# A change to a kernel

A Trainium2 kernel in Tile for eight cores. Each change is traced through the code before it is run; then its result is given, and at the end why.

## The inputs

From the reference program:

~~~python
kernel_name = 'mk_seq_preln_d1_jaxref_r8_2cdfed'
_drawn_inputs = setup_float32
def setup_float32(seed: int=0):
    np.random.seed(seed)
    _w = jnp.asarray
    def _L0_attn_setup():
        import jax, jax.numpy as jnp
        import numpy as np
        N_EMBD = 128
        N_HEAD = 16
        HEAD_SIZE = 64
        LN_EPS = 0.001
        key = jax.random.key(0)
        ks = jax.random.split(key, 7)
        B, S, D, H, E = (4, 256, N_EMBD, N_HEAD, HEAD_SIZE)
        x = jax.random.normal(ks[0], (B, S, D), dtype=jnp.float32)
        scale = 1.0 / np.sqrt(D)
        Wq = jax.random.normal(ks[1], (H, D, E), dtype=jnp.float32) * scale
        Wk = jax.random.normal(ks[2], (H, D, E), dtype=jnp.float32) * scale
        Wv = jax.random.normal(ks[3], (H, D, E), dtype=jnp.float32) * scale
        Wo = jax.random.normal(ks[4], (H * E, D), dtype=jnp.float32) * scale
        gamma = jnp.ones((D,), dtype=jnp.float32)
        beta = jnp.zeros((D,), dtype=jnp.float32)
        return {'x': x, 'Wq': Wq, 'Wk': Wk, 'Wv': Wv, 'Wo': Wo, 'gamma': gamma, 'beta': beta}
    _L0_attn_in = _L0_attn_setup()
    def _L0_ffn_setup():
        import jax, jax.numpy as jnp
        import numpy as np
        TOP_K = 8
        NUM_EXPERTS = 32
        HIDDEN = 128
        EXPERT_DIM = 64
        key = jax.random.key(0)
        k1, k2, k3, k4 = jax.random.split(key, 4)
        hidden_states = jax.random.normal(k1, (1, 256, HIDDEN), dtype=jnp.float32)
        gate_w = jax.random.normal(k2, (NUM_EXPERTS, HIDDEN), dtype=jnp.float32) * 0.02
        gate_up_w = jax.random.normal(k3, (NUM_EXPERTS, 2 * EXPERT_DIM, HIDDEN), dtype=jnp.float32) * 0.02
        down_w = jax.random.normal(k4, (NUM_EXPERTS, HIDDEN, EXPERT_DIM), dtype=jnp.float32) * 0.02
        return {'hidden_states': hidden_states, 'gate_w': gate_w, 'gate_up_w': gate_up_w, 'down_w': down_w}
    _L0_ffn_in = _L0_ffn_setup()
    _d = {'L0_attn_x': _L0_attn_in['x'], 'L0_attn_Wq': _L0_attn_in['Wq'], 'L0_attn_Wk': _L0_attn_in['Wk'], 'L0_attn_Wv': _L0_attn_in['Wv'], 'L0_attn_Wo': _L0_attn_in['Wo'], 'L0_attn_gamma': _L0_attn_in['gamma'], 'L0_attn_beta': _L0_attn_in['beta'], 'L0_ffn_gate_w': _L0_ffn_in['gate_w'], 'L0_ffn_gate_up_w': _L0_ffn_in['gate_up_w'], 'L0_ffn_down_w': _L0_ffn_in['down_w']}
    _x0 = _d['L0_attn_x']
    _d['L0_attn_x'] = jax.random.normal(jax.random.fold_in(jax.random.key(0), 1), (16, 512, 128), dtype=_x0.dtype)
    del _x0
    return _d
def setup_float32(seed=0):
    import zlib
    import numpy as np
    out = dict(_drawn_inputs(seed))
    spreads = {'L0_attn_gamma': (1.0, 0.2), 'L0_attn_beta': (0.0, 0.1)}
    factors = {'L0_ffn_gate_w': 8.0, 'L0_ffn_gate_up_w': 8.0, 'L0_ffn_down_w': 8.0}
    for name, (base, spread) in spreads.items():
        noise = np.random.default_rng([zlib.crc32(name.encode()), seed]).standard_normal(out[name].shape)
        drawn = base * np.exp(spread * noise) if base else spread * noise
        out[name] = jnp.asarray(drawn.astype(out[name].dtype))
    for name, factor in factors.items():
        out[name] = (out[name] * factor).astype(out[name].dtype)
    return out
def setup_inputs():
    return {k: jnp.asarray(v).astype(jnp.bfloat16) for k, v in setup_float32(0).items()}
~~~

## The kernel

This version passes the check below.

~~~python
import concourse.bass as bass
import concourse.tile as tile
from concourse import mybir
BF = mybir.dt.bfloat16
F32 = mybir.dt.float32
AF = mybir.ActivationFunctionType
ALU = mybir.AluOpType
NB = 2
NP = 8
def input_shard_spec():
    return {"L0_attn_x": (("core_a", "core_b", "hbm"), None, None)}
def kernel(tc, ins, outs):
    nc = tc.nc
    x, out = ins["L0_attn_x"], outs[0]
    wd = [nc.dram_tensor(f"wd{b}", [32, 512], BF) for b in range(NB)]
    with (
        tc.sbuf_pool(name="const", bufs=1) as cp,
        tc.sbuf_pool(name="work", bufs=2) as wk,
        tc.sbuf_pool(name="exps", bufs=3) as ep,
        tc.psum_pool(name="psA", bufs=2) as pA,
        tc.psum_pool(name="psC", bufs=2) as pC,
    ):
        x_sb = cp.tile([128, 8, 128], BF, name="x_sb")
        for b in range(NB):
            nc.sync.dma_start(x_sb[:, 4 * b : 4 * b + 4, :], x[b].rearrange("(i p) d -> p i d", p=128))
        wq = cp.tile([128, 16, 64], BF, name="wq")
        wk_ = cp.tile([128, 16, 64], BF, name="wk_")
        wv = cp.tile([128, 16, 64], BF, name="wv")
        nc.scalar.dma_start(wq[:], ins["L0_attn_Wq"].rearrange("h d e -> d h e"))
        nc.scalar.dma_start(wk_[:], ins["L0_attn_Wk"].rearrange("h d e -> d h e"))
        nc.sync.dma_start(wv[:], ins["L0_attn_Wv"].rearrange("h d e -> d h e"))
        gu_sb = cp.tile([128, 32, 128], BF, name="gu_sb")
        nc.sync.dma_start(gu_sb[:], ins["L0_ffn_gate_up_w"].rearrange("e r h -> r e h"))
        dw_sb = cp.tile([128, 32, 64], BF, name="dw_sb")
        nc.sync.dma_start(dw_sb[:], ins["L0_ffn_down_w"].rearrange("e h d -> h e d"))
        wo = cp.tile([128, 8, 128], BF, name="wo")
        nc.sync.dma_start(wo[:], ins["L0_attn_Wo"].rearrange("(k p) d -> p k d", p=128))
        gw = cp.tile([32, 128], BF, name="gw")
        nc.sync.dma_start(gw[:], ins["L0_ffn_gate_w"][:, :])
        gam = cp.tile([128, 128], BF, name="gam")
        bet = cp.tile([128, 128], BF, name="bet")
        for t_, n_ in ((gam, "L0_attn_gamma"), (bet, "L0_attn_beta")):
            a = ins[n_][:]
            nc.sync.dma_start(t_[:], bass.AP(tensor=a.tensor, offset=a.offset, ap=[[0, 128], [1, 128]]))
        ident = cp.tile([128, 128], BF, name="ident")
        nc.gpsimd.memset(ident[:], 1.0)
        nc.gpsimd.affine_select(ident[:], ident[:], pattern=[[-1, 128]], compare_op=ALU.is_equal, fill=0.0, base=0, channel_multiplier=1)
        mhalf = cp.tile([128, 4], F32, name="mhalf")
        nc.gpsimd.memset(mhalf[:], -0.5)
        v_sb = cp.tile([128, 8, 16, 65], BF, name="v_sb")
        nc.gpsimd.memset(v_sb[:, :, :, 64:65], 1.0)
        xln = cp.tile([128, 8, 128], BF, name="xln")
        xlnT = cp.tile([128, 2, 512], BF, name="xlnT")
        hT = [cp.tile([128, 8, 512], BF, name=f"hT{b}") for b in range(NB)]
        rall = cp.tile([128, NB, NP, 8], F32, name="rall")
        gT = cp.tile([128, 16, 2, 2, 64], BF, name="gT")
        dT = cp.tile([128, 16, 128], BF, name="dT")
        gwT = cp.tile([128, 32], BF, name="gwT")
        x1 = [cp.tile([128, 4, 128], F32, name=f"x1_{b}") for b in range(NB)]
        xfT = [cp.tile([128, 512], BF, name=f"xfT{b}") for b in range(NB)]
        wb = [cp.tile([128, 16, 512], BF, name=f"wb{b}") for b in range(NB)]
        mine = [cp.tile([128, 512], BF, name=f"mine{b}") for b in range(NB)]
        every = [cp.tile([128, 8, 512], BF, name=f"every{b}") for b in range(NB)]
        def layernorm(src, dst, eps):
            st = wk.tile([128, 4, 6], F32, name="st")
            mv = wk.tile([128, 4, 2], F32, name="mv")
            rs = wk.tile([128, 4], F32, name="rs")
            for i in range(4):
                nc.vector.bn_stats(st[:, i, :], src[:, i, :])
            for i in range(4):
                nc.vector.bn_aggr(mv[:, i, :], st[:, i, :])
            nc.vector.tensor_scalar(rs[:], mv[:, :, 1], eps, None, ALU.add)
            nc.gpsimd.tensor_tensor(rs[:], rs[:], mhalf[:], ALU.pow)
            for i in range(4):
                nc.vector.tensor_scalar(dst[:, i, :], src[:, i, :], mv[:, i, 0:1], rs[:, i : i + 1], ALU.subtract, ALU.mult)
        def transpose4(dst, src, evac):
            tp = pC.tile([128, 512], BF, name="tp", tag="c")
            for i in range(4):
                nc.tensor.transpose(tp[:, 128 * i : 128 * i + 128], src(i), ident[:])
            evac(dst, tp[:])
        vcopy = lambda o, i: nc.vector.tensor_copy(o, i)
        acopy = lambda o, i: nc.scalar.activation(o, i, AF.Copy)
        def ln1(b):
            layernorm(x_sb[:, 4 * b : 4 * b + 4, :], xln[:, 4 * b : 4 * b + 4, :], 1e-5)
            transpose4(xlnT[:, b, :], lambda i: xln[:, 4 * b + i, :], vcopy)
        def qk(b, hp, ev):
            t = ep.tile([128, 2, 512], BF, name="qk", tag="qk")
            for n, w in enumerate((wq, wk_)):
                ps = pC.tile([128, 512], F32, name="qk_ps", tag="c")
                nc.tensor.matmul(ps[:], w[:, 2 * hp : 2 * hp + 2, :].rearrange("p a b -> p (a b)"), xlnT[:, b, :], start=True, stop=True)
                ev[n](t[:, n, :], ps[:])
            return t
        def vproj(b, i, hh, ev):
            ps = pC.tile([128, 512], F32, name="v_ps", tag="c")
            nc.tensor.matmul(ps[:], xlnT[:, b, 128 * i : 128 * i + 128], wv[:, 8 * hh : 8 * hh + 8, :].rearrange("p a b -> p (a b)"), start=True, stop=True)
            ev(v_sb[:, 4 * b + i, 8 * hh : 8 * hh + 8, 0:64], ps[:].rearrange("p (a b) -> p a b", a=8))
        def scores(t):
            q, k = t[:, 0, :], t[:, 1, :]
            es = []
            u1 = pA.tile([128, 2, 512], F32, name="u1", tag="a")
            for h in range(2):
                r = slice(64 * h, 64 * h + 64)
                nc.tensor.matmul(u1[:, h, :], k[r, 0:128], q[r, 0:512], start=True, stop=True)
            e1 = ep.tile([128, 2, 512], BF, name="e1")
            nc.scalar.activation(e1[:], u1[:], AF.Exp, scale=0.125)
            mask(e1[:, :, 0:128], [[0, 2], [1, 128]])
            u2 = pA.tile([128, 2, 512], F32, name="u2", tag="a")
            for h in range(2):
                r = slice(64 * h, 64 * h + 64)
                nc.tensor.matmul(u2[:, h, 0:384], k[r, 128:256], q[r, 128:512], start=True, stop=True)
            for h in range(2):
                r = slice(64 * h, 64 * h + 64)
                nc.tensor.matmul(u2[:, h, 384:512], k[r, 384:512], q[r, 384:512], start=True, stop=True)
            e2 = ep.tile([128, 2, 512], BF, name="e2")
            nc.scalar.activation(e2[:], u2[:], AF.Exp, scale=0.125)
            for c in (0, 384):
                mask(e2[:, :, c : c + 128], [[0, 2], [1, 128]])
            u3 = pA.tile([128, 2, 512], F32, name="u3", tag="a")
            for h in range(2):
                r = slice(64 * h, 64 * h + 64)
                nc.tensor.matmul(u3[:, h, 0:256], k[r, 256:384], q[r, 256:512], start=True, stop=True)
            e3 = ep.tile([128, 2, 256], BF, name="e3")
            nc.scalar.activation(e3[:], u3[:, :, 0:256], AF.Exp, scale=0.125)
            mask(e3[:, :, 0:128], [[0, 2], [1, 128]])
            def blk(j, i, h):
                if j == 0:
                    return e1[:, h, 128 * i : 128 * i + 128]
                if j == 1:
                    return e2[:, h, 128 * (i - 1) : 128 * i]
                if j == 2:
                    return e3[:, h, 128 * (i - 2) : 128 * (i - 1)]
                return e2[:, h, 384:512]
            return blk
        def mask(ap, pattern):
            nc.gpsimd.affine_select(ap, ap, pattern=pattern, compare_op=ALU.is_ge, fill=0.0, base=0, channel_multiplier=-1)
        def av(b, hp, blk, pB):
            ps = pB.tile([128, 2, 512], F32, name="av", tag="b")
            for i in range(4):
                for h in range(2):
                    c = ((i % 2) * 2 + h) * 65
                    for j in range(i + 1):
                        nc.tensor.matmul(ps[:, i // 2, c : c + 65], blk(j, i, h), v_sb[:, 4 * b + j, 2 * hp + h, :], start=(j == 0), stop=(j == i))
            o = ps[:, :, 0:260].rearrange("p k (s c) -> p k s c", c=65)
            r = rall[:, b, hp, :].rearrange("p (k s) -> p k s", k=2)
            nc.vector.reciprocal(r, o[:, :, :, 64])
            ob = ep.tile([128, 4, 128], BF, name="ob")
            nc.vector.tensor_tensor(
                ob[:].rearrange("p (k i) (h e) -> p k (i h) e", k=2, h=2), o[:, :, :, 0:64], r.unsqueeze(3).to_broadcast([128, 2, 4, 64]), ALU.mult
            )
            transpose4(hT[b][:, hp, :], lambda i: ob[:, i, :], vcopy)
        def weights_prep():
            for g in range(8):
                tp = pC.tile([128, 4, 2, 64], BF, name="gtp", tag="c")
                for e in range(4):
                    nc.tensor.transpose(tp[:, e, :, :].rearrange("p a b -> p (a b)"), gu_sb[:, 4 * g + e, :], ident[:])
                for u in range(2):
                    ev = (vcopy, acopy)[u]
                    ev(gT[:, 2 * g : 2 * g + 2, u, :, :].rearrange("p a b c -> p a (b c)"), tp[:, :, u, :].rearrange("p (a b) c -> p a b c", a=2))
            for g in range(4):
                transpose4(dT[:, 4 * g : 4 * g + 4, :].rearrange("p a b -> p (a b)"), lambda i: dw_sb[:, 8 * g + 2 * i : 8 * g + 2 * i + 2, :].rearrange("p a b -> p (a b)"), (vcopy, acopy)[g % 2])
            tp = pC.tile([128, 32], BF, name="gwtp", tag="c")
            nc.tensor.transpose(tp[:], gw[:], ident[0:32, 0:32])
            vcopy(gwT[:], tp[:])
        def post(b):
            ps = pC.tile([128, 4, 128], F32, name="y_ps", tag="c")
            for i in range(4):
                for hp in range(NP):
                    nc.tensor.matmul(ps[:, i, :], hT[b][:, hp, 128 * i : 128 * i + 128], wo[:, hp, :], start=(hp == 0), stop=(hp == NP - 1))
            y = wk.tile([128, 4, 128], F32, name="y")
            nc.vector.tensor_tensor(y[:], ps[:], xln[:, 4 * b : 4 * b + 4, :], ALU.add)
            yn = wk.tile([128, 4, 128], BF, name="yn")
            layernorm(y[:], yn[:], 1e-3)
            nc.gpsimd.tensor_tensor(yn[:], yn[:], gam[:].unsqueeze(1).to_broadcast([128, 4, 128]), ALU.mult)
            t = wk.tile([128, 4, 128], F32, name="t")
            nc.gpsimd.tensor_tensor(t[:], x_sb[:, 4 * b : 4 * b + 4, :], bet[:].unsqueeze(1).to_broadcast([128, 4, 128]), ALU.add)
            nc.vector.tensor_tensor(x1[b][:], yn[:], t[:], ALU.add)
            xf = wk.tile([128, 4, 128], BF, name="xf")
            layernorm(x1[b][:], xf[:], 1e-5)
            transpose4(xfT[b][:], lambda i: xf[:, i, :], vcopy)
            lp = pC.tile([128, 4, 32], F32, name="lp", tag="c")
            for i in range(4):
                nc.tensor.matmul(lp[:, i, :], xfT[b][:, 128 * i : 128 * i + 128], gwT[:], start=True, stop=True)
            m8 = wk.tile([128, 4, 8], F32, name="m8")
            rp = wk.tile([128, 4, 32], F32, name="rp")
            for i in range(4):
                nc.vector.max(m8[:, i, :], lp[:, i, :])
            for i in range(4):
                nc.vector.match_replace(rp[:, i, :], m8[:, i, :], lp[:, i, :], -1e30)
            d = wk.tile([128, 4, 32], F32, name="d")
            nc.vector.tensor_tensor(d[:], lp[:], m8[:, :, 0:1].to_broadcast([128, 4, 32]), ALU.subtract)
            th = wk.tile([128, 4, 32], F32, name="th")
            nc.scalar.activation(th[:], d[:], AF.Tanh, scale=0.5)
            dn = wk.tile([128, 4, 32], F32, name="dn")
            nc.vector.tensor_scalar(dn[:], th[:], -1.0, 1.0, ALU.mult, ALU.add)
            nc.vector.reciprocal(dn[:], dn[:])
            ee = wk.tile([128, 4, 32], F32, name="ee")
            nc.vector.scalar_tensor_tensor(ee[:], th[:], 1.0, dn[:], ALU.add, ALU.mult)
            es = wk.tile([128, 4, 32], F32, name="es")
            nc.vector.scalar_tensor_tensor(es[:], rp[:], -1e29, ee[:], ALU.is_le, ALU.mult)
            sm = wk.tile([128, 4], F32, name="sm")
            nc.vector.tensor_reduce(sm[:], es[:], mybir.AxisListType.X, ALU.add)
            nc.vector.reciprocal(sm[:], sm[:])
            w = wk.tile([128, 4, 32], BF, name="w")
            nc.vector.tensor_tensor(w[:], es[:], sm[:].unsqueeze(2).to_broadcast([128, 4, 32]), ALU.mult)
            wtp = pC.tile([32, 512], BF, name="wtp", tag="c")
            for i in range(4):
                nc.tensor.transpose(wtp[:, 128 * i : 128 * i + 128], w[:, i, :], ident[:])
            wT = wk.tile([32, 512], BF, name="wT")
            vcopy(wT[:], wtp[:])
            nc.sync.dma_start(wd[b][:, :], wT[:])
            a = wd[b][:, :]
            for h in range(2):
                nc.sync.dma_start(wb[b][64 * h : 64 * h + 64, :, :], bass.AP(tensor=a.tensor, offset=a.offset + h * 512, ap=[[0, 64], [1024, 16], [1, 512]]))
        def ffn(b, pU, pY):
            acc = pY.tile([128, 4, 128], F32, name="acc", tag="y")
            for pp in range(8):
                g = pA.tile([128, 2, 512], F32, name="g", tag="a")
                for q in range(2):
                    nc.tensor.matmul(g[:, q, :], gT[:, 2 * pp + q, 0, :, :].rearrange("p a b -> p (a b)"), xfT[b][:], start=True, stop=True)
                s = ep.tile([128, 2, 512], BF, name="s", tag="s")
                nc.scalar.activation(s[:], g[:], AF.Silu)
                h = ep.tile([128, 2, 512], BF, name="h", tag="h")
                for q in range(2):
                    u = pU.tile([128, 512], F32, name="u", tag="u")
                    nc.tensor.matmul(u[:], gT[:, 2 * pp + q, 1, :, :].rearrange("p a b -> p (a b)"), xfT[b][:], start=True, stop=True)
                    nc.vector.tensor_tensor(h[:, q, :], u[:], s[:, q, :], ALU.mult)
                hw = ep.tile([128, 2, 512], BF, name="hw", tag="hw")
                eng = nc.gpsimd if pp % 2 else nc.vector
                eng.tensor_tensor(hw[:], h[:], wb[b][:, 2 * pp : 2 * pp + 2, :], ALU.mult)
                for q in range(2):
                    for i in range(4):
                        nc.tensor.matmul(acc[:, i, :], hw[:, q, 128 * i : 128 * i + 128], dT[:, 2 * pp + q, :], start=(pp == 0 and q == 0 and i == 0), stop=(pp == 7 and q == 1), skip_group_check=True)
            nc.vector.tensor_tensor(mine[b][:].rearrange("p (a b) -> p a b", a=4), acc[:], x1[b][:], ALU.add)
            with tc.collective(replica_groups=[list(range(8))], shared_outs=[every[b][:]], sems=1) as cc:
                (recv,) = cc.sems
                inc = cc.remote_dma_broadcast_einops(every[b][:], mine[b][:], remote_sem=recv, repeat="R p f -> S p R f")
                cc.wait_inc(recv, inc, acquire=[every[b][:]])
            ov = out.rearrange("(r b) (i p) d -> b p r i d", b=2, p=128)
            for r in range(8):
                nc.sync.dma_start(ov[b][:, r, :, :], every[b][:, r, :].rearrange("p (i d) -> p i d", i=4))
        ln1(0)
        weights_prep()
        pB_ctx = tc.psum_pool(name="psB", bufs=1)
        with pB_ctx as pB:
            pend = None
            for b in range(NB):
                for hp in range(NP):
                    t = qk(b, hp, (acopy, vcopy) if (b, hp) == (0, 0) else (vcopy, vcopy))
                    if hp == 0:
                        for i in range(4):
                            vproj(b, i, 0, vcopy)
                    if hp == 2:
                        for i in range(4):
                            vproj(b, i, 1, vcopy)
                    blk = scores(t)
                    if pend:
                        av(*pend, pB)
                    pend = (b, hp, blk)
                    if b == 0 and hp == 1:
                        ln1(1)
                    if b == 1 and hp == 2:
                        post(0)
            av(*pend, pB)
        with tc.psum_pool(name="psU", bufs=1, reuse_waits="tile") as pU, tc.psum_pool(name="psY", bufs=1, reuse_waits="tile") as pY:
            ffn(0, pU, pY)
            post(1)
            ffn(1, pU, pY)
~~~

## The check

Each version is built for the chip and then run in the instruction-level simulator with its race detector on. The run must end, and the outputs must be finite and agree with the reference within bounds. A version can fail by a data race, a semaphore race, a deadlock, NaN or inf, wrong values, a read of memory that it has not written, or a refusal by the build. The simulator fills memory that was never written with NaN and refuses most reads of bytes that still belong to an earlier tile. Tile gives a tile its slot at its first write; tiles of one tag take their slots in the order in which the code first writes them, while other ready work may be reordered; a deadlock over slots is found when the kernel is built. The race detector takes semaphore waits and drains, with what follows from them, as order. Queue order serves between TensorE's matmuls and transposes, except in the row-tile case below; on another engine it does not order a compute instruction's write after an earlier compute instruction's read, whatever the distance. It also counts as data races, when nothing orders them, two engines on one PSUM bank and 32-partition quadrant, reads included; two matmuls from different row tiles of one tiling mode into one bank and quadrant; and two Pool instructions in which different Q7 cores both read or both write the same 16 partitions, the cores being counted from each operand's start partition. A wait on an engine's compute instruction covers its earlier compute instructions. Most reads of SBUF or PSUM bytes last written under another tensor's name are refused, padding included.

## Change 1, to the kernel above

~~~diff
--- before.py
+++ after.py
@@ -12,7 +12,6 @@
 def kernel(tc, ins, outs):
     nc = tc.nc
     x, out = ins["L0_attn_x"], outs[0]
-    wd = [nc.dram_tensor(f"wd{b}", [32, 512], BF) for b in range(NB)]
     with (
         tc.sbuf_pool(name="const", bufs=1) as cp,
         tc.sbuf_pool(name="work", bufs=2) as wk,
@@ -21,24 +20,34 @@
         tc.psum_pool(name="psC", bufs=2) as pC,
     ):
         x_sb = cp.tile([128, 8, 128], BF, name="x_sb")
-        for b in range(NB):
-            nc.sync.dma_start(x_sb[:, 4 * b : 4 * b + 4, :], x[b].rearrange("(i p) d -> p i d", p=128))
         wq = cp.tile([128, 16, 64], BF, name="wq")
         wk_ = cp.tile([128, 16, 64], BF, name="wk_")
         wv = cp.tile([128, 16, 64], BF, name="wv")
-        nc.scalar.dma_start(wq[:], ins["L0_attn_Wq"].rearrange("h d e -> d h e"))
-        nc.scalar.dma_start(wk_[:], ins["L0_attn_Wk"].rearrange("h d e -> d h e"))
-        nc.sync.dma_start(wv[:], ins["L0_attn_Wv"].rearrange("h d e -> d h e"))
-        gu_sb = cp.tile([128, 32, 128], BF, name="gu_sb")
-        nc.sync.dma_start(gu_sb[:], ins["L0_ffn_gate_up_w"].rearrange("e r h -> r e h"))
+        gu_sb = cp.tile([128, 2, 16, 128], BF, name="gu_sb")
         dw_sb = cp.tile([128, 32, 64], BF, name="dw_sb")
-        nc.sync.dma_start(dw_sb[:], ins["L0_ffn_down_w"].rearrange("e h d -> h e d"))
         wo = cp.tile([128, 8, 128], BF, name="wo")
-        nc.sync.dma_start(wo[:], ins["L0_attn_Wo"].rearrange("(k p) d -> p k d", p=128))
         gw = cp.tile([32, 128], BF, name="gw")
-        nc.sync.dma_start(gw[:], ins["L0_ffn_gate_w"][:, :])
         gam = cp.tile([128, 128], BF, name="gam")
         bet = cp.tile([128, 128], BF, name="bet")
+        def load_x(b):
+            nc.sync.dma_start(x_sb[:, 4 * b : 4 * b + 4, :], x[b].rearrange("(p i) d -> p i d", i=4))
+        def load_w(t_, n_, lo, hi):
+            nc.sync.dma_start(t_[:, lo:hi, :], ins[n_][lo:hi].rearrange("h d e -> d h e"))
+        load_x(0)
+        load_w(wq, "L0_attn_Wq", 0, 8)
+        load_w(wk_, "L0_attn_Wk", 0, 8)
+        ga = ins["L0_ffn_gate_up_w"][:, :, :]
+        guv = [bass.AP(tensor=ga.tensor, offset=ga.offset + 8192 * g, ap=[[16384, 32], [2048, 4], [1, 2048]]) for g in range(2)]
+        nc.scalar.dma_start(gu_sb[:, 0, :, :].rearrange("p c h -> p (c h)"), guv[0])
+        load_w(wv, "L0_attn_Wv", 0, 8)
+        load_x(1)
+        load_w(wq, "L0_attn_Wq", 8, 16)
+        load_w(wk_, "L0_attn_Wk", 8, 16)
+        load_w(wv, "L0_attn_Wv", 8, 16)
+        nc.sync.dma_start(gu_sb[:, 1, :, :].rearrange("p c h -> p (c h)"), guv[1])
+        nc.sync.dma_start(dw_sb[:], ins["L0_ffn_down_w"].rearrange("e h d -> h e d"))
+        nc.sync.dma_start(wo[:], ins["L0_attn_Wo"].rearrange("(k p) d -> p k d", p=128))
+        nc.sync.dma_start(gw[:], ins["L0_ffn_gate_w"][:, :])
         for t_, n_ in ((gam, "L0_attn_gamma"), (bet, "L0_attn_beta")):
             a = ins[n_][:]
             nc.sync.dma_start(t_[:], bass.AP(tensor=a.tensor, offset=a.offset, ap=[[0, 128], [1, 128]]))
@@ -53,12 +62,12 @@
         xlnT = cp.tile([128, 2, 512], BF, name="xlnT")
         hT = [cp.tile([128, 8, 512], BF, name=f"hT{b}") for b in range(NB)]
         rall = cp.tile([128, NB, NP, 8], F32, name="rall")
-        gT = cp.tile([128, 16, 2, 2, 64], BF, name="gT")
+        gT = cp.tile([128, 2, 16, 128], BF, name="gT")
         dT = cp.tile([128, 16, 128], BF, name="dT")
         gwT = cp.tile([128, 32], BF, name="gwT")
         x1 = [cp.tile([128, 4, 128], F32, name=f"x1_{b}") for b in range(NB)]
         xfT = [cp.tile([128, 512], BF, name=f"xfT{b}") for b in range(NB)]
-        wb = [cp.tile([128, 16, 512], BF, name=f"wb{b}") for b in range(NB)]
+        wb = [cp.tile([128, 512], BF, name=f"wb{b}") for b in range(NB)]
         mine = [cp.tile([128, 512], BF, name=f"mine{b}") for b in range(NB)]
         every = [cp.tile([128, 8, 512], BF, name=f"every{b}") for b in range(NB)]
         def layernorm(src, dst, eps):
@@ -82,7 +91,7 @@
         acopy = lambda o, i: nc.scalar.activation(o, i, AF.Copy)
         def ln1(b):
             layernorm(x_sb[:, 4 * b : 4 * b + 4, :], xln[:, 4 * b : 4 * b + 4, :], 1e-5)
-            transpose4(xlnT[:, b, :], lambda i: xln[:, 4 * b + i, :], vcopy)
+            transpose4(xlnT[:, b, :].rearrange("p (n i) -> p i n", i=4), lambda i: xln[:, 4 * b + i, :], lambda o, i: vcopy(o, i.rearrange("p (i n) -> p i n", i=4)))
         def qk(b, hp, ev):
             t = ep.tile([128, 2, 512], BF, name="qk", tag="qk")
             for n, w in enumerate((wq, wk_)):
@@ -148,24 +157,20 @@
                 ob[:].rearrange("p (k i) (h e) -> p k (i h) e", k=2, h=2), o[:, :, :, 0:64], r.unsqueeze(3).to_broadcast([128, 2, 4, 64]), ALU.mult
             )
             transpose4(hT[b][:, hp, :], lambda i: ob[:, i, :], vcopy)
-        def weights_prep():
-            for g in range(8):
-                tp = pC.tile([128, 4, 2, 64], BF, name="gtp", tag="c")
-                for e in range(4):
-                    nc.tensor.transpose(tp[:, e, :, :].rearrange("p a b -> p (a b)"), gu_sb[:, 4 * g + e, :], ident[:])
-                for u in range(2):
-                    ev = (vcopy, acopy)[u]
-                    ev(gT[:, 2 * g : 2 * g + 2, u, :, :].rearrange("p a b c -> p a (b c)"), tp[:, :, u, :].rearrange("p (a b) c -> p a b c", a=2))
-            for g in range(4):
-                transpose4(dT[:, 4 * g : 4 * g + 4, :].rearrange("p a b -> p (a b)"), lambda i: dw_sb[:, 8 * g + 2 * i : 8 * g + 2 * i + 2, :].rearrange("p a b -> p (a b)"), (vcopy, acopy)[g % 2])
+        def prep_g(u, n, ev):
+            transpose4(gT[:, u, 4 * n : 4 * n + 4, :].rearrange("p a b -> p (a b)"), lambda i: gu_sb[:, u, 4 * n + i, :], ev)
+        def prep_d(n, ev):
+            dv = dw_sb[:].rearrange("p e (q c) -> p c (e q)", q=4)
+            transpose4(dT[:, 4 * n : 4 * n + 4, :].rearrange("p a b -> p (a b)"), lambda i: dv[:, 4 * n + i, :], ev)
+        def prep_gate(ev):
             tp = pC.tile([128, 32], BF, name="gwtp", tag="c")
             nc.tensor.transpose(tp[:], gw[:], ident[0:32, 0:32])
-            vcopy(gwT[:], tp[:])
+            ev(gwT[:], tp[:])
         def post(b):
             ps = pC.tile([128, 4, 128], F32, name="y_ps", tag="c")
             for i in range(4):
                 for hp in range(NP):
-                    nc.tensor.matmul(ps[:, i, :], hT[b][:, hp, 128 * i : 128 * i + 128], wo[:, hp, :], start=(hp == 0), stop=(hp == NP - 1))
+                    nc.tensor.matmul(ps[:, i, :], hT[b][:, hp, :].rearrange("p (n i) -> p i n", i=4)[:, i, :], wo[:, hp, :], start=(hp == 0), stop=(hp == NP - 1))
             y = wk.tile([128, 4, 128], F32, name="y")
             nc.vector.tensor_tensor(y[:], ps[:], xln[:, 4 * b : 4 * b + 4, :], ALU.add)
             yn = wk.tile([128, 4, 128], BF, name="yn")
@@ -202,31 +207,27 @@
             nc.vector.reciprocal(sm[:], sm[:])
             w = wk.tile([128, 4, 32], BF, name="w")
             nc.vector.tensor_tensor(w[:], es[:], sm[:].unsqueeze(2).to_broadcast([128, 4, 32]), ALU.mult)
-            wtp = pC.tile([32, 512], BF, name="wtp", tag="c")
-            for i in range(4):
-                nc.tensor.transpose(wtp[:, 128 * i : 128 * i + 128], w[:, i, :], ident[:])
-            wT = wk.tile([32, 512], BF, name="wT")
-            vcopy(wT[:], wtp[:])
-            nc.sync.dma_start(wd[b][:, :], wT[:])
-            a = wd[b][:, :]
-            for h in range(2):
-                nc.sync.dma_start(wb[b][64 * h : 64 * h + 64, :, :], bass.AP(tensor=a.tensor, offset=a.offset + h * 512, ap=[[0, 64], [1024, 16], [1, 512]]))
+            wtp = pC.tile([128, 512], BF, name="wtp", tag="c")
+            for i in range(4):
+                wx = w[:, i, :].unsqueeze(2).to_broadcast([128, 32, 4])
+                nc.tensor.transpose(wtp[:, 128 * i : 128 * i + 128], wx, ident[:])
+            vcopy(wb[b][:], wtp[:])
         def ffn(b, pU, pY):
             acc = pY.tile([128, 4, 128], F32, name="acc", tag="y")
             for pp in range(8):
                 g = pA.tile([128, 2, 512], F32, name="g", tag="a")
                 for q in range(2):
-                    nc.tensor.matmul(g[:, q, :], gT[:, 2 * pp + q, 0, :, :].rearrange("p a b -> p (a b)"), xfT[b][:], start=True, stop=True)
+                    nc.tensor.matmul(g[:, q, :], gT[:, 0, 2 * pp + q, :], xfT[b][:], start=True, stop=True)
                 s = ep.tile([128, 2, 512], BF, name="s", tag="s")
                 nc.scalar.activation(s[:], g[:], AF.Silu)
                 h = ep.tile([128, 2, 512], BF, name="h", tag="h")
                 for q in range(2):
                     u = pU.tile([128, 512], F32, name="u", tag="u")
-                    nc.tensor.matmul(u[:], gT[:, 2 * pp + q, 1, :, :].rearrange("p a b -> p (a b)"), xfT[b][:], start=True, stop=True)
+                    nc.tensor.matmul(u[:], gT[:, 1, 2 * pp + q, :], xfT[b][:], start=True, stop=True)
                     nc.vector.tensor_tensor(h[:, q, :], u[:], s[:, q, :], ALU.mult)
                 hw = ep.tile([128, 2, 512], BF, name="hw", tag="hw")
                 eng = nc.gpsimd if pp % 2 else nc.vector
-                eng.tensor_tensor(hw[:], h[:], wb[b][:, 2 * pp : 2 * pp + 2, :], ALU.mult)
+                eng.tensor_tensor(hw[:], h[:], wb[b][:].unsqueeze(1).to_broadcast([128, 2, 512]), ALU.mult)
                 for q in range(2):
                     for i in range(4):
                         nc.tensor.matmul(acc[:, i, :], hw[:, q, 128 * i : 128 * i + 128], dT[:, 2 * pp + q, :], start=(pp == 0 and q == 0 and i == 0), stop=(pp == 7 and q == 1), skip_group_check=True)
@@ -235,31 +236,42 @@
                 (recv,) = cc.sems
                 inc = cc.remote_dma_broadcast_einops(every[b][:], mine[b][:], remote_sem=recv, repeat="R p f -> S p R f")
                 cc.wait_inc(recv, inc, acquire=[every[b][:]])
-            ov = out.rearrange("(r b) (i p) d -> b p r i d", b=2, p=128)
-            for r in range(8):
-                nc.sync.dma_start(ov[b][:, r, :, :], every[b][:, r, :].rearrange("p (i d) -> p i d", i=4))
+            ov = out.rearrange("(r b) (p i) d -> b p r (i d)", b=2, i=4)
+            nc.sync.dma_start(ov[b], every[b][:])
         ln1(0)
-        weights_prep()
-        pB_ctx = tc.psum_pool(name="psB", bufs=1)
-        with pB_ctx as pB:
-            pend = None
-            for b in range(NB):
-                for hp in range(NP):
-                    t = qk(b, hp, (acopy, vcopy) if (b, hp) == (0, 0) else (vcopy, vcopy))
-                    if hp == 0:
-                        for i in range(4):
-                            vproj(b, i, 0, vcopy)
-                    if hp == 2:
-                        for i in range(4):
-                            vproj(b, i, 1, vcopy)
-                    blk = scores(t)
-                    if pend:
-                        av(*pend, pB)
-                    pend = (b, hp, blk)
-                    if b == 0 and hp == 1:
-                        ln1(1)
-                    if b == 1 and hp == 2:
-                        post(0)
+        steps = [(b, hp) for b in range(NB) for hp in range(NP)]
+        prep = [(prep_g, u, n) for u in range(2) for n in range(4)] + [(prep_d, n) for n in range(4)] + [(prep_gate,)]
+        with tc.psum_pool(name="psB", bufs=1) as pB:
+            qks = {0: qk(0, 0, (vcopy, acopy))}
+            for n in range(4):
+                f, *a = prep.pop(0)
+                f(*a, acopy)
+            pend, pend2 = None, None
+            for n, (b, hp) in enumerate(steps):
+                blk = scores(qks.pop(n))
+                if n + 1 < len(steps):
+                    qks[n + 1] = qk(*steps[n + 1], (vcopy, acopy if n % 2 else vcopy))
+                if n == 0:
+                    for i in range(4):
+                        vproj(0, i, 0, vcopy)
+                if pend:
+                    av(*pend, pB)
+                pend = (b, hp, blk)
+                if n == 1:
+                    ln1(1)
+                if hp in (1, 2) and b == 0:
+                    vproj(b, 2 * hp - 2, 1, vcopy)
+                    vproj(b, 2 * hp - 1, 1, vcopy)
+                if b == 0 and 3 <= hp < 7:
+                    vproj(1, hp - 3, 0, vcopy)
+                if b == 1 and hp in (0, 1):
+                    vproj(b, 2 * hp, 1, vcopy)
+                    vproj(b, 2 * hp + 1, 1, vcopy)
+                if prep and n >= 2:
+                    f, *a = prep.pop(0)
+                    f(*a, vcopy)
+                if b == 1 and hp == 2:
+                    post(0)
             av(*pend, pB)
         with tc.psum_pool(name="psU", bufs=1, reuse_waits="tile") as pU, tc.psum_pool(name="psY", bufs=1, reuse_waits="tile") as pY:
             ffn(0, pU, pY)
~~~

### Trace

1. The hunks, in order.
 - The `wd` DRAM tensors go.
 - Loads: x becomes `"(p i) d -> p i d", i=4`; wq, wk_ and wv load in halves of 8 heads; `gu_sb` becomes [128,2,16,128], filled through the hand-built `guv`.
 - `gT` becomes [128,2,16,128]; `wb` becomes [128,512].
 - `ln1` writes xlnT through a permuted view.
 - `prep_g`, `prep_d`, `prep_gate` replace `weights_prep`; `prep_d` reads a strided `dw_sb`.
 - `post` reads hT with stride 4; `wtp` becomes [128,512], transposed from a broadcast `wx`.
 - `ffn` indexes the new gT and broadcasts wb.
 - The output store becomes one DMA.
 - The main loop is software-pipelined: qk one step ahead, prep and vproj spread out.

2. Token order. With `(p i)`, x_sb[p, i] holds token 4p+i. transpose i gives tp[d, 128i+p] = token 4p+i. The evacuation views dst as `"p (n i) -> p i n"`, so dst[d, i, n] is column 4n+i, and the source `"p (i n) -> p i n"` is column 128i+n. Column 4n+i therefore receives token 4n+i: xlnT is in natural order and the causal masks hold. `transpose4` passes `dst` and `tp[:]` to evac; the lambda rearranges only the second. Shapes are [128,4,128] on both sides.

3. V and attention. vproj uses xlnT columns 128i..128i+127, natural tokens, so key block j matches k[r,128j..]. av writes ob natural, and hT columns are natural. `post` takes hT viewed `"p (n i) -> p i n"` at [:, i, :], tokens 4n+i on output partition n. That agrees with xln[:, 4b+i, :] and x_sb. The stationary operand has a stride of 4 elements within a partition, dim 0 being partitions. Legal.

4. Gate-up load. The tensor is (32,128,128), 16384 elements per expert. guv[g] starts at 8192g, with dims [16384,32],[2048,4],[1,2048]: expert e, quarter q, then 2048 contiguous elements = 16 rows of 128. Its shape is [32,4,2048]; the destination is [128,2048]. Do those shapes agree for a DMA? Both have 262144 elements. In DMA order e,q flattens to p=4e+q, since 16384 = 4*2048 and the two leading dims merge into [2048,128]. The bare AP does not have equal shape, though. The passing code's wb load used an AP of [64,16,512] against an equal-shaped destination. Whether the DMA builder compares shapes or element counts is not in the printed lines. The author wrote a 3-dim AP where [[2048,128],[1,2048]] cannot serve: at g=0, p=4e+q would start at 2048p = 8192e+2048q, while the needed start is 16384e+2048q. So the merge stated above is wrong: e steps 16384 and q covers only 8192. The three dims are needed, and the correct mapping is p=4e+q with row 64g+16q+c.

5. Meaning of that mapping: gu_sb[4e+q, u, c, h] = gate_up[e, 64u+16q+c, h]. u=0 gives gate rows and u=1 up rows, as the old reshape `tp[:, e, u, :]` gave. prep_g transposes gu_sb[:, u, 4n+i, :] from [128 p, 128 h] to [h, p], so gT[h, u, c, 4e+q] is the weight of hidden feature 16q+c for expert e. In ffn, index 2pp+q plays c, and g's output partition is 4e+q' for feature 16q'+c. All 16 c times 128 partitions cover 32*64 features.

6. Down weights. dw_sb[h, e, d] with `"p e (q c) -> p c (e q)", q=4` has column index 16q+c. Can a rearrange group (e q) after the split? e has stride 64 and q has stride 16 with count 4: 4*16=64, so the group merges to one stride of 16 over 128. dv[:, c, :] is [128 h, 128], stride 16. The transpose gives dT[4e+q, c, h] = down[e,h,16q+c], matching step 5. Every partition and c pairs correctly.

7. Routing weights. w[:, i, :] is [128 tokens, 32]; unsqueeze and broadcast give [128,32,4] with step 0 innermost. The transpose input is 128 columns, output [128,128]: wtp[4e+q, 128i+n] = w[n,i,e]. `wx` is 3-dimensional while the output and ident are 2-dimensional. Would the builder refuse that? In transpose the data is one matmul operand, with 32*4=128 elements along the free side; out is [128,128]. An element-step encoding permits [1,32],[0,4]. The Trainium skill's SBUF page says every later dim is a step along the partition, and nothing there forbids zero. FWL's column-step range, on the TensorE page, is a speed condition. The builder's own shape assertion is not printed, so it remains a residual risk. Output dtype BF equals the input dtype; each pair is an aligned word (unit step, even run).

8. Column order: xfT comes from xf[:, i, :], so column 128i+n is token 4n+i, the same as wtp. wb is [128,512], broadcast over q by `unsqueeze(1).to_broadcast([128, 2, 512])`, valid because expert depends only on the partition. acc[n, i, :] is then token 4n+i, consistent with x1.

9. Output. every[b] is [128,8,512]; ov[b] is `"(r b) (p i) d -> b p r (i d)"`: i and d are adjacent and contiguous, 4*128=512. Shape [128,8,512] on both sides, token 4p+i. mine is laid out (i d). Correct.

10. PSUM banks: pA 2 bufs * 2 banks = 4, pC 2, psB one of 2 banks: 8. Later psU 1 and psY 1 replace psB. Unchanged. `wtp` at [128,512] BF is 1 KiB, one bank. SBUF shrinks: wb loses 30 KiB across both tiles.

11. Tag order. The first qk(0,0) precedes the preps on tag c; each c tile is evacuated before two later ones need it. qk rotates over 3 buffers: at step n scores(n) is issued and then qk(n+1) written; at most two live. e1, e2, e3 with 3 bufs: blk(n) is read by av at n+1, after scores(n+1) writes; two live. `pend2` is unused. No slot cycle appears.

12. Prep timing. 13 items: 4 popped up front, 9 popped at n=2..10. post(0) is called at b=1, hp=2, n=10, and needs gwT. At n=10 the pop precedes `post(0)`: n=2..5 take prep_g u=1, n=6..9 take prep_d, n=10 takes prep_gate, issued just before. gwT is written in time.

13. V coverage. Batch 0 half 0 is written at n=0, before av at n=1. Half 1 at hp 1: i=0,1; hp 2: i=2,3. av with hp=4 is issued at n=5. Batch 1 half 0: hp 3..6, i=0..3. Half 1 at b=1, hp 0,1. av(1,0) runs at n=9. ln1(1) is at n=1, before vproj(1,..) at n=3 and qk(1,0) at n=7. av(0,7) is issued at n=8, so hT[0] is complete before post(0). The one-column of v_sb is memset whole.

14. Halved loads: wq 0:8 and 8:16 write disjoint ranges, all under the same tile; qk slices 2hp..2hp+1 never straddle 8. `ins[n_][lo:hi]` keeps three dims. The e-side source runs 64 contiguous elements.

15. Engines: prep evacuations use ScalarE and VectorE; Pool still reads only SBUF. The old DRAM round trip through wd, and its waits, vanish together with the buffer; wb is now written by VectorE and read by VectorE and Pool, a tracked tile dependency.

16. Forecast: the index algebra closes everywhere. The riskiest new accesses are the [32,4,2048] source into [128,2048] and the 3-dim broadcast transpose operand; step 4's element order and step 7's step encoding support them, without a printed line on shape checking. A pass is the likelier result, with a build refusal as the main alternative.

Verdict before the run: it passes the check (chance of passing: 77 in 100).

### Result

The version was refused by the build.

~~~text
AssertionError: matmul: the stationary operand (lhsT) lowers to [[128, 128], [1, 32], [0, 4]], which must be a [K, M] pattern with exactly one free dimension (got 3 dims including the partition dim); slice or rearrange lhsT so its free dims merge (the compiler back end: "RHS AP can only have one free dimension")
~~~

## Trying a fix

The message refuses a stationary operand of pattern `[[128, 128], [1, 32], [0, 4]]`: 128 partitions, then two free dims, where exactly one is allowed. The line `wx = w[:, i, :].unsqueeze(2).to_broadcast([128, 32, 4])` makes it, and `nc.tensor.transpose` passes its data as lhsT. Step 1 over 32 and step 0 over 4 cannot merge, since one step would need 1 = 4 * 0. Step 7 took the encoding to permit both dims. The repeated weights can lie in SBUF as 128 contiguous elements per token block, column 4e+q holding expert e. A VectorE copy through a broadcast view writes them, keeping the on-chip route to `wb`. The other strided stationary operands merge: `dv[:, 4 * n + i, :]` is step 16 over 128, because 4 * 16 = 64, and the `hT` view is step 4 over 128.

~~~diff
--- before.py
+++ after.py
@@ -208,8 +208,9 @@
             w = wk.tile([128, 4, 32], BF, name="w")
             nc.vector.tensor_tensor(w[:], es[:], sm[:].unsqueeze(2).to_broadcast([128, 4, 32]), ALU.mult)
+            wx = wk.tile([128, 4, 128], BF, name="wx")
+            vcopy(wx[:].rearrange("p i (e q) -> p i e q", q=4), w[:].unsqueeze(3).to_broadcast([128, 4, 32, 4]))
             wtp = pC.tile([128, 512], BF, name="wtp", tag="c")
             for i in range(4):
-                wx = w[:, i, :].unsqueeze(2).to_broadcast([128, 32, 4])
-                nc.tensor.transpose(wtp[:, 128 * i : 128 * i + 128], wx, ident[:])
+                nc.tensor.transpose(wtp[:, 128 * i : 128 * i + 128], wx[:, i, :], ident[:])
             vcopy(wb[b][:], wtp[:])
         def ffn(b, pU, pY):
~~~

Each `wx[:, i, :]` is now 128 contiguous elements, one free dim, and the copy preserves the BF values. The tile adds 1 KiB per buffer, 2 KiB in all, well under the 30 KiB that the smaller `wb` tiles freed. The copy's source has three dims after the partition at most, as the `av` operands have. The refusal came while `post(0)` was built, so `ffn`, the store and the simulated values remain untested; they are the main risk. Chance of passing: 84 in 100.

The patched version passed the check.

The run confirms that the build accepts `wx[:, i, :]` as a stationary operand and that the hunks hold together, values included, in the simulator; it was not run on a chip, and no hunk was tested alone. The patch cures the fault. It gives up the transpose straight from `w`, for one more VectorE copy and a `wx` tile. Writing the repeats in the multiply that makes `w` is another place to mend.

## Why change 1 failed

The message gives the rule: after merging, a stationary operand keeps one dim beside the partitions, and the data of a transpose is such an operand. Before the change, `post` transposed the plain `w[:, i, :]`, 32 columns at one step. The repetition came later, in the DMA from `wd`, whose source pattern `[[0, 64], [1024, 16], [1, 512]]` repeats on the DRAM side, so no TensorE operand carried it.

On a chip. The build refuses this version, so no program exists and nothing reaches a chip.

The trace in hindsight. Step 7 met the right line and asked the right question, whether the builder would refuse the 3-dimensional `wx`. It let the line through on "An element-step encoding permits [1,32],[0,4]" and on finding no ban on a zero step. The zero step was the wrong thing to test: the number of dims left after merging decides. Step 16 ranked this operand among the riskiest accesses but counted step 7's encoding as support, and its forecast of a pass was wrong, though it named a build refusal as the main alternative.

The printed code gave a hint. Where the kernel's matmuls and transposes take a weight slice of several free dims as the stationary operand, it is flattened with `rearrange("p a b -> p (a b)")`. The `dv` and `hT` slices each reduce to one stride; `wx` could not.

Step 4 first claimed that e and q of `guv` merge, then withdrew it correctly. The patched version keeps that load and passes, so its shape and element order were accepted.

To carry over. When a change passes a broadcast or rearranged view as the stationary operand of a matmul or as a transpose's data, write out its [step, count] pairs and check that everything after the partition dim merges into one; a step-0 repeat inside a unit-step dim does not.
